# A change to a kernel

A Trainium2 kernel in raw Bass. Each change is traced through the code before it is run; then its result is given, and at the end why.

## The inputs

The reference program's inputs, by name, type and shape:

~~~text
x: float32 [8, 256, 256]
ctx_2048: float32 [8, 77, 512]
mask_BxS2_ik0: int32 [8, 77]
mask_BxS2_if0: int32 [8, 77]
L0_xattn_b: float32 [1]
L0_ffn_gate_w: float32 [256, 8]
L0_ffn_Wg: float32 [8, 256, 704]
L0_ffn_Wu: float32 [8, 256, 704]
L0_ffn_Wd: float32 [8, 704, 256]
L0_ffn_Sg: float32 [256, 352]
L0_ffn_Su: float32 [256, 352]
L0_ffn_Sd: float32 [352, 256]
L1_xattn_W_in: float32 [256, 256]
L1_xattn_b_in: float32 [256]
L1_xattn_g_res: float32 [256]
L1_xattn_g_init: float32 [512]
L1_ffn_gate_w: float32 [32, 256]
L1_ffn_e_bias: float32 [32]
L1_ffn_up_w: float32 [32, 128, 256]
L1_ffn_down_w: float32 [32, 256, 128]
L1_ffn_shared_up_w: float32 [512, 256]
L1_ffn_shared_down_w: float32 [256, 512]
~~~

## The kernel

This version passes the check below. Parts that the changes do not touch are left out, as marked.

~~~python
from contextlib import ExitStack
import numpy as np
import concourse.bass as bass
from concourse import mybir
F32 = mybir.dt.float32
BF16 = mybir.dt.bfloat16
I32 = mybir.dt.int32
U32 = mybir.dt.uint32
ALU = mybir.AluOpType
ACT = mybir.ActivationFunctionType
AX = mybir.AxisListType
P = 128
B, S, D = 8, 256, 256
NT = B * S // P
NG = NT // 4
GB = (0, 4, 8, 12, NT)
# ... lines 17 to 19 left out
E0, I0, IS0 = 8, 704, 352
IR = 64
E1 = 32
NBLK = NT * 2 + E0 - 1
WE = 4 * I0 + 6 * D
WSH = 4 * IS0 + 3 * D
SC = 4
TOPK = 6
RW = 300
RW0, TRASH0 = D + 4, NBLK * P + P
RK, RC, RT6 = D, D + 8, D + 40
# ... lines 31 to 37 stand in the diff
RSQ_SCALE = 64.0 / 9.0
CI = 0
CL = CI + P
CT = CL + 77
CT2 = CT + 77
CIO = CT2 + 512
CTC = CIO + NBLK
CJ = CTC + 2
CTR = CJ + 1
CIM = CTR + P
CLO = CIM + 16
CT6 = CLO + 64
CT0 = CT6 + NT
CWR = CT0 + NT
NC_ = CWR + 32
# ... lines 53 to 106 left out
class Lane:
    def __init__(self, e, signals):
        self.e, self.s, self.dry = e, signals, isinstance(e, Dry)
        self.count, self.met, self.order, self.copy, self.last = {}, {}, {}, None, None
    def up(self, name, key, by):
# ... lines 112 to 117 left out
        self.last = (name, *key)
        self.s.at[self.copy, name, key] = n
        return self.s.sem(home), by
    def mark(self, name, *key):
        return self.up(name, key, 1)
    def land(self, name, *key):
        return self.up(name, key, 16)
    def wait_ge(self, name, *key):
        if any(isinstance(k, int) and k < 0 for k in key):
            return
        value = self.s.at.get((self.copy, name, key), self.s.at.get((None, name, key)))
        if value is None:
            if not self.dry:
                raise KeyError((self.copy, name, key))
            return
        home = SHARED.get(name, name)
        if self.met.get(home, 0) < value:
            self.met[home] = value
            self.e.wait_ge(self.s.sem(home), value)
# ... lines 137 to 158 left out
def bc(ap, n):
    return ap.unsqueeze(len(ap.shape)).broadcast_to([*ap.shape, n])
# ... lines 161 to 171 left out
BLOCKS = (35, 36, 37, 38, NBLK)
SPLIT = EARLY + BLOCKS[0] - 3
# ... lines 174 to 176 left out
GROUP = {i: g for g in range(NR) for i in range(GB[g], GB[g + 1])}
ROWS = {n: [] for n in range(NT + 7)}
for i_ in range(NT):
    ROWS[9 + i_ if i_ < 8 else (16, 17, 17, 18)[i_ - 8] if i_ < 12 else 13 + i_ // 2].append(i_)
ROUTED = {}
# ... lines 182 to 225 left out
def build(nc, x, ctxt, vb, mask, plT, b0, gate0, w0, w0s, winT, b_in, g_res, g_init, gate1, e_bias, w1, consts, out):
# ... lines 227 to 235 left out
    with ExitStack() as st:
        def alloc(st, name, shape, dt=F32):
            return st.enter_context(nc.sbuf_tensor(name, shape, dt))
# ... lines 239 to 241 left out
        X = sb("X", [P, NT, D])
        CC = sb("CC", [P, NC_])
# ... lines 244 to 259 left out
        XT = sb("XT", [P, 2, 2, P])
# ... lines 261 to 263 left out
        PR = sb("PR", [P, 2, NT])
        SLOT = sb("SLOT", [P, 2, NT], U32)
        TAB = sb("TAB", [1, NBLK + 1], I32)
        PB = st.enter_context(nc.psum_tensor("PB", [P, 8, 512], F32))
        ident = CC[:, CI:CI + P]
        WS = sb("WS", [P, WSH])
        WK = sb("WK", [P, 5152])
# ... lines 271 to 275 left out
        ROOM = MEM[:, 23808:36904]
        CX = ROOM[0:KV, 0:4096].rearrange("k (b d) -> k b d", b=B)
        A = ROOM[:, 4096:8320]
        XNA = ROOM[:, 8320:12480].rearrange("p (t d) -> p t d", t=NT)
# ... lines 280 to 305 left out
        LG0 = WK[:, 0:128].rearrange("p (t e) -> p t e", t=NT)
        m8 = WK[:, 128:256].rearrange("p (t e) -> p t e", t=NT)
        i8 = WK[:, 256:384].bitcast(U32).rearrange("p (t e) -> p t e", t=NT)
        if_ = WK[:, 384:512].rearrange("p (t e) -> p t e", t=NT)
        A1 = WK[:, 1280:1408].rearrange("p (t e) -> p t e", t=NT)
        A2 = WK[:, 1408:1536].rearrange("p (t e) -> p t e", t=NT)
        MM = WK[:, 1536:1600].bitcast(BF16).rearrange("p (t e) -> p t e", t=NT)
        TT = WK[:, 1600:1728].rearrange("p (t e) -> p t e", t=NT)
# ... lines 314 to 316 left out
        SF = WK[:, 1752:1784].rearrange("p (k t) -> p k t", k=2)
        T1 = WK[:, 1784:1912]
        T2 = A[0:1, 256:256 + NBLK * 32].rearrange("p (i e) -> p i e", e=32)
        LOWER = WK[:, 1912:2168].rearrange("p (g e f) -> p g e f", g=4, e=8)
        PAGE_I, PAGE_S = (WK[:, a:a + 32].bitcast(I32) for a in (2316, 2348))
        PAGE_U = WK[:, 2380:2420]
        PAGE_G = WK[:, 2452:2460]
        PAGE_N, PAGE_L, PAGE_B, PAGE_V, PAGE_O, PAGE_Z, PAGE_F, PAGE_D, PAGE_E = (
            WK[:, a:a + 32].rearrange("p (g e) -> p g e", g=4)
            for a in (2420, 2460, 2492, 2524, 2556, 2588, 2620, 2652, 2684))
        PAGE_T = WK[:, 2716:2724]
        TF = WK[0:1, 2224:2224 + NBLK + 1]
        XS = WK[:, 1536:1536 + 3 * RW0].rearrange("p (a d) -> p a d", a=3)
        SGB = WK[:, 512:512 + 768]
        HB = WK[:, 3020:3020 + 1536].rearrange("p (a c) -> p a c", a=2)
        XLATE = WK[:, 4556:5068].rearrange("p (a d) -> p a d", a=2)
# ... lines 333 to 338 left out
        XR = MEM[:, 27904:27904 + NT * RW].rearrange("p (t c) -> p t c", t=NT)
        GY = MEM[:, 32704:34752].rearrange("p (a k d) -> p a k d", a=4, k=2)
        XQ = MEM[:, 34752:35776].rearrange("p (a d) -> p a d", a=4)
# ... lines 342 to 367 left out
        SCAN = MB1[:, 1424:1568].rearrange("p (a c) -> p a c", a=3)
        EV = MB1[:, 832 + 8:840 + 8]
        PAGES = EV[0:1, 5:6].bitcast(I32)
        Y6 = [MEM[:, a + 1536 * k:a + 1536 * k + 1536] for a, m in ((23808, 5), (0, 6)) for k in range(m)]
        def iota(n, m=NT):
            return CC[:, CIO:CIO + n].unsqueeze(1).broadcast_to([P, m, n])
# ... lines 374 to 380 stand in the diff
            return (packed[b // 4] >> (5 * (b % 4))) & (E1 - 1)
        def ctx_of(b):
            return "in_ctx1" if b > 1 else "in_ctx0"
        def pe_program(q):
            e = q.e
            def job_row(u):
# ... lines 387 to 389 left out
                for b in range(4):
                    t = e.matmul(PB[:, 7, b * KV:(b + 1) * KV], PLB[:, 4 * u + b, :], CC[0:KV, CT:CT + KV],
# ... lines 392 to 404 left out
            def job_dp(k):
# ... lines 406 to 408 left out
                q.wait_ge("dpa", k - 1)
                e.matmul(PB[0:KV, 7, :], CC[0:KV, CL:CL + KV], HP[:, k % 2, :, :].rearrange("k b d -> k (b d)"),
                         start=True, stop=True).then_inc(*q.mark("dp", k))
            jobs = {0: [(job_row, 0)], 1: [(job_row, 1)], 6: [(job_cnt, 0)], 7: [(job_cnt, 1)], 8: [(job_cnt, 2)],
                    10: [(job_cnt, 3)], 13: [(job_dp, 0)], 14: [(job_dp, 1)], 15: [(job_dp, 2)], 16: [(job_dp, 3)]}
            def queries(i, routed):
# ... lines 415 to 417 left out
                q.wait_ge("xtr", routed[1])
# ... lines 419 to 421 left out
                if i % 2 == 0:
# ... lines 423 to 425 left out
                    q.wait_ge("xtr", routed[0])
# ... lines 427 to 430 left out
            def scores(i):
                q.wait_ge("xt", i)
                q.wait_ge("kb", i // 2)
                q.wait_ge("s1", i - 1)
                for c in range(2):
                    t = e.matmul(PB[:, 2 + c, 0:4 * KV], XT[:, i % 2, c, :],
                                 KB[:, i // 2 % 2, c, :, :].rearrange("p h k -> p (h k)"), start=True, stop=True)
                t.then_inc(*q.mark("scores", i))
            def turn_probs(i):
                q.wait_ge("ex", i)
                q.wait_ge("pt", i - 1)
                q.wait_ge("set", "pad")
                for c in range(5):
                    t = e.transpose(PB[:, 4 + c // 4, (c % 4) * P:(c % 4 + 1) * P], SSW[:, i % 2, c * P:(c + 1) * P], ident)
                t.then_inc(*q.mark("tp", i))
            def values(i):
                q.wait_ge("pt", i)
                q.wait_ge(f"in_v{min(i // 4, 1)}")
                q.wait_ge("o1", i - 1)
                for c in range(5):
                    t = e.matmul(PB[:, 6, HEADS[c][0] * 33:(HEADS[c][-1] + 1) * 33], PT[:, c * P:(c + 1) * P],
                                 VB[:, i // 2, VCOL[c]:VCOL[c + 1]], start=(c == 0), stop=(c == 4), skip_group_check=True)
                t.then_inc(*q.mark("pv", i))
            def router_turn(i, n):
                k = i % 2
                q.wait_ge("xnb", i)
                q.wait_ge(*(("xt", min(n, NT - 1)) if k else ("kb", min(n, NT - 1) // 2)))
                q.wait_ge("xtr", i - 2)
                for c in range(2):
                    t = e.transpose(PB[:, k, 256 + c * P:256 + (c + 1) * P], XNA[:, i, c * P:(c + 1) * P], ident)
                t.then_inc(*q.mark("rt", i))
            def router(i, n):
                q.wait_ge("xtr", i)
                q.wait_ge("in_sm", 3)
                q.wait_ge("o1", min(n - 4, NT - 1))
                if n > NT + 4:
                    q.wait_ge("lgc", 0)
                for c in range(2):
# ... lines 469 to 491 stand in the diff
                    q.wait_ge(*busy[k])
            def turn_x(n, nb):
                kind, i = item(n, nb)
                src = XS[:, i % 3, :] if kind == "b" else XNA[:, i, :] if i < EARLY else XLATE[:, i % 2, :]
                if kind == "b":
                    q.wait_ge(f"xs{i % 3}", i)
# ... lines 498 to 508 stand in the diff
                    if i == 0:
                        q.wait_ge("in_dw", 1)
                    q.wait_ge("tab")
                    regs[i] = e.value_load(TAB[0:1, i:i + 1], min_val=0, max_val=E0 - 1)
                    o = up_out(n)
                    for m in range(2):
                        q.wait_ge("xtb", n)
                        q.wait_ge(f"uw{m}{i % (3 - m)}", i)
                        q.wait_ge("h", n - 2)
                        for c in range(7 - 3 * m):
                            to = (c + 8 * m) * P
                            for k in range(2):
                                t = e.matmul(o[:, to:to + P], UPW[m][i % (3 - m)][:, k, c * P:(c + 1) * P],
                                             XT[:, n % 2, k, :], start=(k == 0), stop=(k == 1))
                        t.then_inc(*q.mark(f"up{m}", n))
# ... lines 524 to 540 stand in the diff
                for g, k in steps_of(n, nb):
                    if not late and k in (1, 2, 3, 4) and n + 1 < EARLY + nb + LATE:
                        q.wait_ge("xtb", n + 1)
# ... lines 544 to 546 left out
            def down(n, nb):
                kind, i = item(n, nb)
                base, nch = 4 * IS0, 6 if kind == "b" else 3
                q.wait_ge("h", n)
                q.wait_ge("y", n - 1)
                idle(7)
                for j in range(nch):
                    m = IS0 - 2 * P if kind == "s" and j == 2 else P
                    w = (DW[:, bass.ds(regs[i], 1), j * D:(j + 1) * D].rearrange("p e c -> p (e c)") if kind == "b"
                         else WS[:, base + j * D:base + (j + 1) * D])
                    t = e.matmul(PB[:, 7, 0:D], HB[0:m, n % 2, j * P:(j + 1) * P], w[0:m, :],
                                 start=(j == 0), stop=(j == nch - 1))
                t.then_inc(*q.mark("dn", n))
            def mid(g, name, b6=2, b7=3):
# ... lines 561 to 571 left out
                if name == "wi":
                    q.wait_ge("win", 1)
                    q.wait_ge("dpa", 3)
# ... lines 575 to 606 left out
                if name == "rank":
# ... lines 608 to 613 left out
                    for i in range(4):
                        t = e.matmul(PB[:, b7, (i + 1) * 32:160], ONB[:],
                                     smb[:, i, :].unsqueeze(1).broadcast_to([P, 4 - i, 32]), start=False,
# ... lines 617 to 619 left out
                if name == "pages":
                    q.wait_ge("d2")
                    q.wait_ge("set1", "ones")
                    idle(3)
                    e.matmul(PB[:, 3, 0:P], ONF, D2, start=True, stop=True).then_inc(*q.mark("pages"))
            def block_iteration(n, nb):
                if n + 1 < EARLY + nb + LATE:
# ... lines 627 to 634 stand in the diff
            e.matmul(PB[:, 5, 0:128], TRB[:], MM.rearrange("p t e -> p (t e)"), start=True, stop=False,
                     skip_group_check=True)
            for i in range(NT):
                if i + 1 < NT:
                    e.matmul(PB[:, 5, (i + 1) * 8:128], ONB[:], MM[:, i, :].unsqueeze(1).broadcast_to([P, NT - 1 - i, 8]),
                             start=False, stop=False, skip_group_check=True)
                t = e.matmul(PB[:, 5, 128 + 8 * (i // 4):160], ONB[:],
# ... lines 642 to 651 stand in the diff
                c, g = UNITS[n]
                lo, hi = GB[g] * P, GB[g + 1] * P
                q.wait_ge("in_w1s")
# ... lines 655 to 657 left out
                for k in range(2):
                    t = e.matmul(PB[:, n % 2, 0:hi - lo], W1S[:, c, k * P:(k + 1) * P], XTA[:, k, lo:hi],
# ... lines 660 to 729 left out
            def end1(c):
# ... lines 731 to 733 left out
                for i in range(8, NT, 2):
# ... lines 735 to 743 left out
                    e.matmul(o, ident, X[:, i, :], start=False, stop=True).then_inc(*q.mark("sum", i))
            q.copies(number1, [2 * n for n in PAIRS], end1)
        def act_program(q):
# ... lines 747 to 752 left out
            def normed(i):
                q.wait_ge("norm1", (0, 1, 3, 3)[i // 4])
                q.wait_ge("tq", i - 2)
                e.activation(XN[:, i % 2, :], X[:, i, :], ACT.Identity, bias=BX[:, i:i + 1],
                             scale=R2[:, i:i + 1]).then_inc(*q.mark("xn", i))
            def turned_queries(i):
                q.wait_ge("tq", i)
                q.wait_ge("scores", i - 2)
                e.activation(XT[:, i % 2, :, :].rearrange("p c t -> p (c t)"), PB[:, 1, 0:D], ACT.Copy).then_inc(
                    *q.mark("xt", i))
                if i % 2 == 0:
# ... lines 764 to 766 left out
                    q.wait_ge("scores", 2 * b - 3)
# ... lines 768 to 772 left out
            def turned_probs(i):
                q.wait_ge("tp", i)
                q.wait_ge("pv", i - 1)
                e.activation(PT, PB[:, 4:6, :].rearrange("p u c -> p (u c)")[:, 0:5 * P], ACT.Copy).then_inc(
                    *q.mark("pt", i))
            def turned_rows(i):
                q.wait_ge("rt", i)
                q.wait_ge("lg", i - 2)
                e.activation(XTR[:, i % 2, :, :].rearrange("p c t -> p (c t)"), PB[:, i % 2, 256:512],
                             ACT.Copy).then_inc(*q.mark("xtr", i))
            def router_rows(i):
                q.wait_ge("norm2", i // 4)
                e.activation(XNA[:, i, 0:D], X[:, i, :], ACT.Identity, bias=BX[:, i:i + 1],
                             scale=RS[:, i:i + 1]).then_inc(*q.mark("xnb", i))
            def exponentials(i):
                q.wait_ge("s2", i)
                s = SS[:, i % 2, :, :]
                e.activation(s, s, ACT.Exp).then_inc(*q.mark("ex", i))
            def patches(k):
# ... lines 792 to 817 stand in the diff
                q.wait_ge("up0", n)
                q.wait_ge("h", n - 1)
                if kind == "b":
                    o = up_out(n)
                    e.activation(SGB[:, 0:5 * P], o[:, 0:5 * P], ACT.Silu)
                    e.activation(SGB[P - IR:P, 5 * P:6 * P], o[0:IR, 5 * P:6 * P], ACT.Silu).then_inc(*q.mark("sg", n))
                else:
                    bg, w = shared_banks(n, nb)[0], IS0 - 2 * P
                    e.activation(SGB[:, 0:2 * P], PB[:, bg, 0:2 * P], ACT.Silu)
                    e.activation(SGB[0:w, 2 * P:3 * P], PB[0:w, bg, 2 * P:3 * P], ACT.Silu).then_inc(*q.mark("sg", n))
            def mid(g, name, b6=2, b7=3):
                a = GB[g]
                if name in ("q1", "q2"):
                    to = XQ if name == "q1" else XR[:, a:a + 4, 0:D]
# ... lines 832 to 838 left out
                if name == "t1":
                    for h, b in ((0, b6), (1, b7)):
                        q.wait_ge("t1", g, h)
                        q.wait_ge("wi", g - 1, h)
                        e.activation(XP[h].rearrange("p j c t -> p (j c t)"), PB[:, b, :], ACT.Copy).then_inc(
# ... lines 844 to 857 left out
            def block_iteration(n, nb):
                count = EARLY + nb + LATE
                if n + 1 < count:
                    turned_x(n + 1)
                if n < count:
                    banks = (4, 5) if n >= EARLY + nb else (6, 7)
# ... lines 864 to 867 left out
                    gates(n, nb)
                    for g, name in steps:
                        if name in ("t1", "t2"):
# ... lines 871 to 880 stand in the diff
            def up1(n):
                c, g = UNITS[n]
                w = (GB[g + 1] - GB[g]) * P
# ... lines 884 to 888 left out
            def end0(c):
                nb = BLOCKS[c]
                last, count = EARLY + nb - 1, EARLY + nb + LATE
                for n in range(SPLIT, count):
# ... lines 893 to 900 left out
            def step(s, n_pairs):
# ... lines 902 to 911 left out
                if s + 1 < n_pairs:
                    q.wait_ge("bt", s + 1)
                    q.wait_ge("bu", s - 2)
                    e.activation(XTB[:, (s + 1) % 3, :, :, :].rearrange("p a k t -> p (a k t)"), PB[:, (s + 1) % 2, :],
                                 ACT.Copy).then_inc(*q.mark("bxt", s + 1))
# ... lines 917 to 923 left out
            def end1(c):
# ... lines 925 to 927 left out
                for i in range(8, NT, 2):
                    q.wait_ge("sum", i)
                    e.activation(X[:, i, :], PB[:, i // 2, 0:D], ACT.Copy).then_inc(*q.mark("end", i))
# ... lines 931 to 934 left out
        def dve_program(q):
# ... lines 936 to 975 left out
            def stats(i, name, *after):
                k = len(means) % 4
                q.wait_ge(*after)
                if len(means) > 3:
                    q.wait_ge(*means[-4])
                e.bn_stats(BNS[:, k, :], X[:, i, :]).then_inc(*q.mark(name + "_raw"))
                q.wait_ge(*q.last)
                e.bn_aggr(MV[:, i, :], BNS[:, k, :]).then_inc(*q.mark(name, i))
                means.append(q.last)
            behind = []
# ... lines 986 to 989 left out
            def finish():
                while behind:
                    tick()
            def norm_steps(g, after, first, n=1):
# ... lines 994 to 1085 left out
            jobs = {0: [(job_row, 0), (first_norm, 1)], 1: [(job_row, 1)], 2: [(job_neg,)], 3: [(job_mark, 0)],
# ... lines 1087 to 1090 left out
            def scores(i, all_):
                s = SS[:, i % 2, :, :]
                b = i // 2
                q.wait_ge("scores", i)
                q.wait_ge(*masked)
                q.wait_ge("tp", i - 2)
                e.tensor_tensor(s.rearrange("p (u h) k -> p u h k", u=2),
                                PB[:, 2:4, 0:4 * KV].rearrange("p u (h k) -> p u h k", h=4),
                                MB[:, b * KV:(b + 1) * KV].unsqueeze(1).unsqueeze(1).broadcast_to([P, 2, 4, KV]),
                                ALU.add).then_inc(*q.mark("s1", i))
# ... lines 1101 to 1103 left out
                q.wait_ge("s1", i)
                q.wait_ge("s2", i - 1)
                e.tensor_reduce(M8[:], s, AX.X, ALU.max).then_inc(*q.mark("mx", i))
            def values(i):
                po = PB[:, 6, 0:NH * 33].rearrange("p (h d) -> p h d", h=NH)
                q.wait_ge("pv", i)
                e.reciprocal(RD[:], po[:, :, DH]).then_inc(*q.mark("att_v"))
                q.wait_ge(*q.last)
                q.wait_ge("o2", i - 1)
                e.tensor_tensor(OT, po[:, :, 0:DH], RD[:].unsqueeze(2).broadcast_to([P, NH, DH]), ALU.mult).then_inc(
                    *q.mark("o1", i))
            def logits(k, lo, hi):
                q.wait_ge("lg", hi - 1)
                e.tensor_copy(LG0[:, lo:hi, :], PB[:, 6, 264 + 8 * lo:264 + 8 * hi].rearrange("p (t e) -> p t e", e=8)
                              ).then_inc(*q.mark("lgc", k))
            first_norm(0)
            finish()
            q.wait_ge("in_mask")
            e.tensor_scalar(MB, MI, -1.0, 1.0, ALU.mult, ALU.add).then_inc(*q.mark("att_v"))
            q.wait_ge(*q.last)
            q.wait_ge("in_b0")
            e.tensor_scalar(MB, MB, -1e30, B0[:, 0:1], ALU.mult, ALU.add).then_inc(*q.mark("att_v"))
# ... lines 1126 to 1234 stand in the diff
                                PAGE_E[0:1, :, :].rearrange("p g e -> p (g e)").unsqueeze(1).broadcast_to([1, NBLK, 32]),
                                ALU.is_ge).then_inc(*q.mark("l0_v"))
                q.wait_ge(*q.last)
                e.tensor_tensor(T2, T2, CC[0:1, CWR:CWR + 32].unsqueeze(1).broadcast_to([1, NBLK, 32]), ALU.mult).then_inc(
                    *q.mark("l0_v"))
                q.wait_ge(*q.last)
                e.tensor_reduce(TF[:, 0:NBLK], T2, AX.X, ALU.add)
                e.tensor_copy(TF[:, NBLK:NBLK + 1], PAGE_G[0:1, 4:5]).then_inc(*q.mark("l0_v"))
                q.wait_ge(*q.last)
                e.tensor_copy(TAB[:], TF).then_inc(*q.mark("tab"))
            scale = {}
            def late_rows(n, nb):
                kind, i = item(n, nb)
                if kind == "s" and i >= EARLY:
# ... lines 1249 to 1252 left out
            def target(n, nb):
                kind, i = item(n, nb)
                if kind == "b":
                    xs = XS[:, i % 3, :]
                    q.wait_ge(f"xs{i % 3}", i)
                    e.tensor_scalar(DT[:, i % 4, 0:1], xs[:, D:D + 1], float(-i * P), CC[:, CJ:CJ + 1], ALU.add,
                                    ALU.not_equal).then_inc(*q.mark("l0_v"))
                    q.wait_ge(*q.last)
                    e.tensor_scalar(DT[:, i % 4, 2:3], xs[:, D + 3:D + 4], DT[:, i % 4, 0:1], xs[:, D + 2:D + 3], ALU.mult,
                                    ALU.add).then_inc(*q.mark("l0_v"))
                    scale[n] = q.last
                    e.tensor_scalar(DT[:, i % 4, 1:2], CC[:, CJ:CJ + 1], float(i * P), xs[:, D + 1:D + 2], ALU.add,
                                    ALU.max).then_inc(*q.mark("l0_v"))
# ... lines 1266 to 1268 left out
            def hidden(n, nb):
# ... lines 1270 to 1288 left out
            def result(n, nb):
                kind, i = item(n, nb)
                q.wait_ge("dn", n)
                if kind == "s":
                    done = q.mark("done0") if n == EARLY + nb + LATE - 1 else q.mark("y", n)
                    e.tensor_tensor(X[:, i, :], X[:, i, :], PB[:, 7, 0:D], ALU.add).then_inc(*done)
                else:
                    q.wait_ge(f"ys{i % 2}", i - 2)
                    q.wait_ge(*scale[n])
                    e.tensor_scalar(YS[:, i % 2, :], PB[:, 7, 0:D], DT[:, i % 4, 2:3], None, ALU.mult).then_inc(
                        *q.mark("y", n))
            def block_iteration(n, nb):
                count = EARLY + nb + LATE
                if EARLY + nb <= n + 2 < count:
                    late_rows(n + 2, nb)
                if n + 1 < count:
                    target(n + 1, nb)
                if n < count:
                    if item(n, nb) == ("b", 12):
                        route_init()
# ... lines 1309 to 1314 stand in the diff
                    *q.mark(*name))
            def norm2(g, name, scale, shift, *off):
                a, b = GB[g], GB[g + 1]
# ... lines 1318 to 1321 left out
            def mid(g, name, b6=2, b7=3):
                a, b = GB[g], GB[g + 1]
                if name == "sum":
                    for i in range(4):
                        q.wait_ge(f"ga{i}", a + i)
                    if g < 3:
                        q.wait_ge("y", EARLY - 1)
                    else:
                        q.wait_ge("done0")
                    for j in range(2):
                        done = q.mark("gy", g) if j else q.mark("mid_v")
                        e.tensor_tensor(X[:, a:b, :], X[:, a:b, :], GY[:, :, j, :], ALU.add).then_inc(*done)
# ... lines 1334 to 1432 left out
            def slots(g, b7):
                a, b = GB[g], GB[g + 1]
                loc, tot = PB[:, b7, 0:128].rearrange("p (t e) -> p t e", t=4), PB[:, b7, 128:160]
                n_new, upto = SCAN[:, 0, 16:48], SCAN[:, 1, 16:48]
# ... lines 1437 to 1448 left out
                e.tensor_tensor(wide, bc(OVER, 4), CC[:, CIM:CIM + 4].unsqueeze(1).broadcast_to([P, E1, 4]),
                                ALU.is_gt).then_inc(*q.mark("mid_v"))
                q.wait_ge(*q.last)
                e.tensor_reduce(n_new, wide, AX.X, ALU.add).then_inc(*q.mark("mid_v"))
# ... lines 1453 to 1458 left out
                e.tensor_tensor(NEW, upto, n_new, ALU.subtract).then_inc(*q.mark("mid_v"))
                q.wait_ge(*q.last)
                e.tensor_scalar(NEW, NEW, float(P), EV[:, 0:1], ALU.mult, ALU.add).then_inc(*q.mark("mid_v"))
                q.wait_ge(*q.last)
                e.tensor_tensor(DELTA, NEW, DELTA, ALU.subtract).then_inc(*q.mark("mid_v"))
# ... lines 1464 to 1475 left out
            def pages_left(g):
                n_new, upto = SCAN[:, 0, 16:48], SCAN[:, 1, 16:48]
# ... lines 1478 to 1485 left out
                e.tensor_scalar(T32, upto, EV[:, 1:2], CC[:, CJ:CJ + 1], ALU.add, ALU.is_le).then_inc(*q.mark("mid_v"))
                q.wait_ge(*q.last)
                e.tensor_reduce(EV[:, 2:3], T32, AX.X, ALU.add).then_inc(*q.mark("mid_v"))
                q.wait_ge(*q.last)
                e.scalar_tensor_tensor(EV[:, 3:4], EV[:, 2:3], float(E1), EV[:, 2:3], ALU.is_lt, ALU.mult).then_inc(
# ... lines 1491 to 1494 left out
                e.scalar_tensor_tensor(EV[:, 0:1], upto[:, 31:32], float(P), EV[:, 0:1], ALU.mult, ALU.add)
                e.tensor_tensor(EV[:, 1:2], EV[:, 1:2], upto[:, 31:32], ALU.add).then_inc(*q.mark("base", g))
            def left(n, nb):
# ... lines 1498 to 1510 stand in the diff
                mid(g, name)
                if name == "left":
                    pages_left(g)
# ... lines 1514 to 1517 left out
            def number_pages():
                q.wait_ge("base", NR - 1)
                e.tensor_scalar(D2, ident, EV[:, 4:5], None, ALU.mult).then_inc(*q.mark("d2"))
            def page_experts():
# ... lines 1522 to 1525 left out
                e.scalar_tensor_tensor(pack, e4[:, :, 3], float(E1), e4[:, :, 2], ALU.mult, ALU.add).then_inc(*q.mark("l1_v"))
                for j in (1, 0):
                    q.wait_ge(*q.last)
                    e.scalar_tensor_tensor(pack, pack, float(E1), e4[:, :, j], ALU.mult, ALU.add).then_inc(*q.mark("l1_v"))
# ... lines 1530 to 1713 left out
        def sp_program(q):
# ... lines 1715 to 1751 left out
            def up_weights(i, m, nb):
                if i < nb:
# ... lines 1754 to 1757 left out
                    lo, hi = ((0, 7 * P), (7 * P, 11 * P))[m]
# ... lines 1759 to 1824 left out
            def fetch6(i, pairs):
# ... lines 1826 to 1830 left out
                upto = 6 * GB[GROUP[i] + 1] + 31
                upto = upto if upto < 112 else 2 * pairs - 1
# ... lines 1833 to 1915 left out
    for c, h, to, a, m in SPANS:
# ... lines 1917 to 1920 left out
def kernel(**inputs):
# ... lines 1922 to 1938 left out
    for name, a in given.items():
        a = np.ascontiguousarray(a)
        arrays[f"in_{name}"] = a
        args.append(nc.dram_tensor(f"in_{name}", a.shape, _mybir.dt.from_np(a.dtype), kind="ExternalInput").ap())
    args.append(nc.dram_tensor("out_x", (B, S, D), _mybir.dt.float32, kind="ExternalOutput").ap())
# ... lines 1944 to 1946 left out
~~~

## The check

Each version is built for the chip and then run in the instruction-level simulator with its race detector on. The run must end, and the outputs must be finite and agree with the reference within bounds. A version can fail by a data race, a semaphore race, a deadlock, NaN or inf, wrong values, a read of memory that it has not written, or a refusal by the build. The simulator fills memory that was never written with NaN and refuses most reads of bytes that still belong to an earlier tile.

## Change 1, to the kernel above

~~~diff
--- before.py
+++ after.py
@@ -31,7 +31,7 @@
 NB1 = (B * S * TOPK + E1 * (P - 1)) // P
 TRASH = P * P + P
 LOW = -3.0e38
-EARLY = 14
+EARLY, FILL = 14, 3
 LATE = NT - EARLY
 EPS = 1e-5
 RSQ_MAGIC = 1597463007.0
@@ -374,7 +374,9 @@
         def up_out(n):
             return PB[:, 3 * (n % 2):3 * (n % 2) + 3, :].rearrange("p b c -> p (b c)")
         def shared_banks(n, nb):
-            return (0, 2) if n >= EARLY + nb else (3 * (n % 2), 3 * (n % 2) + 1)
+            return (5, 2) if n == 0 else (0, 2) if n >= EARLY + nb else (3 * (n % 2), 3 * (n % 2) + 1)
+        def turn_place(n):
+            return PB[:, 7, D:2 * D] if n < FILL else PB[:, 6, 0:D]
         def four_experts(q, k):
             return q.e.value_load(TABE[0:1, k:k + 1], min_val=0, max_val=E1 ** 4 - 1)
         def expert(packed, b):
@@ -469,23 +471,6 @@
                     t = e.matmul(PB[:, 6, 264 + i * 8:264 + (i + 1) * 8], XTR[:, i % 2, c, :], G0[:, c, :],
                                  start=(c == 0), stop=(c == 1))
                 t.then_inc(*q.mark("lg", i))
-            routed = [-1, -1]
-            for n in range(NT + 7):
-                if 0 <= n - 1 < NT:
-                    scores(n - 1)
-                if n < NT:
-                    queries(n, routed)
-                for i in ROUTED.get(n, ()):
-                    router(i, n)
-                if 0 <= n - 3 < NT:
-                    values(n - 3)
-                if 0 <= n - 2 < NT:
-                    turn_probs(n - 2)
-                for i in ROWS.get(n - 1, ()):
-                    router_turn(i, n)
-                    routed[i % 2] = i
-                for f, k in jobs.get(n, ()):
-                    f(k)
             regs, busy = {}, {}
             def idle(k):
                 if k in busy:
@@ -498,11 +483,30 @@
                 elif i >= EARLY:
                     q.wait_ge("xl", i)
                 q.wait_ge("xtb", n - 1)
-                q.wait_ge("lgc", 1)
-                idle(6)
+                if n < FILL:
+                    q.wait_ge("dpa", 3)
+                    q.wait_ge("y", n - 2)
+                else:
+                    q.wait_ge("lgc", 1)
+                    idle(6)
+                to = turn_place(n)
                 for c in range(2):
-                    t = e.transpose(PB[:, 6, c * P:(c + 1) * P], src[:, c * P:(c + 1) * P], ident)
+                    t = e.transpose(to[:, c * P:(c + 1) * P], src[:, c * P:(c + 1) * P], ident)
                 t.then_inc(*q.mark("tx", n))
+            def shared_up(n, m, nb=NBLK):
+                q.wait_ge("xtb", n)
+                q.wait_ge("in_ws")
+                if n < FILL:
+                    q.wait_ge("s1", NT - 1)
+                    q.wait_ge("pt", NT - 1)
+                b = shared_banks(n, nb)[m]
+                for c in range(3):
+                    w = min(P, IS0 - c * P)
+                    for k in range(2):
+                        a = (2 * m + k) * IS0 + c * P
+                        t = e.matmul(PB[0:w, b, c * P:(c + 1) * P], WS[:, a:a + w], XT[:, n % 2, k, :],
+                                     start=(k == 0), stop=(k == 1))
+                t.then_inc(*q.mark(f"up{m}", n))
             def up(n, nb):
                 kind, i = item(n, nb)
                 if kind == "b":
@@ -524,17 +528,9 @@
                         if m == 0:
                             between(n, nb)
                 else:
-                    q.wait_ge("xtb", n)
-                    q.wait_ge("in_ws")
                     q.wait_ge("h", n - 1 if n >= EARLY + nb else n - 2)
-                    for m, b in enumerate(shared_banks(n, nb)):
-                        for c in range(3):
-                            w = min(P, IS0 - c * P)
-                            for k in range(2):
-                                a = (2 * m + k) * IS0 + c * P
-                                t = e.matmul(PB[0:w, b, c * P:(c + 1) * P], WS[:, a:a + w], XT[:, n % 2, k, :],
-                                             start=(k == 0), stop=(k == 1))
-                        t.then_inc(*q.mark(f"up{m}", n))
+                    for m in range(2):
+                        shared_up(n, m, nb)
                     between(n, nb)
             def between(n, nb):
                 late = n >= EARLY + nb
@@ -627,8 +623,39 @@
                     turn_x(n + 1, nb)
                 if n < EARLY + nb + LATE:
                     up(n, nb)
-            q.wait_ge("lgc", 1)
-            turn_x(0, NBLK)
+            routed = [-1, -1]
+            for n in range(NT + 7):
+                if 0 <= n - 1 < NT:
+                    scores(n - 1)
+                if n < NT:
+                    queries(n, routed)
+                if n == NT + 2:
+                    shared_up(0, 0)
+                for i in ROUTED.get(n, ()):
+                    router(i, n)
+                if 0 <= n - 3 < NT:
+                    values(n - 3)
+                if 0 <= n - 2 < NT:
+                    turn_probs(n - 2)
+                if n == NT + 2:
+                    shared_up(0, 1)
+                if n == NT + 4:
+                    shared_up(1, 1)
+                for i in ROWS.get(n - 1, ()):
+                    router_turn(i, n)
+                    routed[i % 2] = i
+                if n in (NT + 1, NT + 2):
+                    turn_x(n - NT - 1, NBLK)
+                if n == NT + 3:
+                    shared_up(1, 0)
+                if n == NT + 4:
+                    down(0, NBLK)
+                for f, k in jobs.get(n, ()):
+                    f(k)
+            turn_x(2, NBLK)
+            down(1, NBLK)
+            shared_up(2, 0)
+            q.wait_ge("h", 0)
             q.wait_ge("mm")
             q.wait_ge("trb")
             q.wait_ge("set", "onb")
@@ -642,10 +669,11 @@
                              MM[:, i, :].unsqueeze(1).broadcast_to([P, 4 - i // 4, 8]), start=False, stop=(i == NT - 1),
                              skip_group_check=True)
             t.then_inc(*q.mark("rank0"))
-            for n in range(SPLIT):
+            shared_up(2, 1)
+            turn_x(FILL, NBLK)
+            for n in range(FILL, SPLIT):
                 block_iteration(n, NBLK)
-                if n >= 1:
-                    down(n - 1, NBLK)
+                down(n - 1, NBLK)
             q.wait_ge("tab")
             number = e.value_load(TAB[0:1, NBLK:NBLK + 1], min_val=0, max_val=P)
             def up1(n):
@@ -792,26 +820,11 @@
                 q.wait_ge("dp", k)
                 e.activation(DPA[0:KV, 2 * k:2 * k + 2, :].rearrange("k b d -> k (b d)"), PB[0:KV, 7, :],
                              ACT.Copy).then_inc(*q.mark("dpa", k))
-            normed(0)
-            for n in range(NT + 7):
-                if n < NT:
-                    turned_queries(n)
-                if 0 <= n - 2 < NT:
-                    turned_probs(n - 2)
-                for i in ROWS.get(n - 1, ()):
-                    turned_rows(i)
-                if n + 1 < NT:
-                    normed(n + 1)
-                if 0 <= n - 1 < NT:
-                    exponentials(n - 1)
-                if 13 <= n < 17:
-                    patches(n - 13)
-                for i in ROWS.get(n, ()):
-                    router_rows(i)
             def turned_x(n):
                 q.wait_ge("tx", n)
+                q.wait_ge("scores", NT - 1)
                 q.wait_ge("up1", n - 2)
-                e.activation(XT[:, n % 2, :, :].rearrange("p c t -> p (c t)"), PB[:, 6, 0:D], ACT.Copy).then_inc(
+                e.activation(XT[:, n % 2, :, :].rearrange("p c t -> p (c t)"), turn_place(n), ACT.Copy).then_inc(
                     *q.mark("xtb", n))
             def gates(n, nb):
                 kind, i = item(n, nb)
@@ -871,10 +884,33 @@
                             mid(g, name, *banks)
                         if name in ("sum", "wi"):
                             mid(g, "q1" if name == "sum" else "q2")
-            turned_x(0)
+            normed(0)
+            for n in range(NT + 7):
+                if n < NT:
+                    turned_queries(n)
+                if 0 <= n - 2 < NT:
+                    turned_probs(n - 2)
+                for i in ROWS.get(n - 1, ()):
+                    turned_rows(i)
+                if n in (NT + 3, NT + 5):
+                    gates((n - NT - 3) // 2, NBLK)
+                if n == NT + 6:
+                    turned_x(2)
+                if n + 1 < NT:
+                    normed(n + 1)
+                if 0 <= n - 1 < NT:
+                    exponentials(n - 1)
+                if 13 <= n < 17:
+                    patches(n - 13)
+                for i in ROWS.get(n, ()):
+                    router_rows(i)
+                if n in (NT + 1, NT + 2):
+                    turned_x(n - NT - 1)
             q.wait_ge("pr0")
             e.activation(PR[:, 1, :], PR[:, 0, :], ACT.Exp).then_inc(*q.mark("pre"))
-            for n in range(SPLIT):
+            gates(2, NBLK)
+            turned_x(FILL)
+            for n in range(FILL, SPLIT):
                 block_iteration(n, NBLK)
             q.wait_ge("tab")
             number = e.value_load(TAB[0:1, NBLK:NBLK + 1], min_val=0, max_val=P)
@@ -1126,109 +1162,6 @@
             masked = q.last
             q.wait_ge("in_cc")
             e.tensor_copy(TRB[:], CC[:, CTR:CTR + P]).then_inc(*q.mark("trb"))
-            for n in range(NT + 7):
-                if 0 <= n - 1 < NT:
-                    scores(n - 1, n % 4 == 3 and n + 1 < NT or n % 4 == 1 and n > 8 or n == 16)
-                if 0 <= n - 4 < NT:
-                    stats(n - 4, "st", "o2", n - 4)
-                if 0 <= n - 3 < NT:
-                    values(n - 3)
-                for f, *k in jobs.get(n, ()):
-                    f(*k)
-                if n % 4 == 3 and 4 <= n < NT + 4:
-                    behind.append(norm_steps(n // 4 - 1, ("st", n - 4), False))
-                    if n > NT:
-                        finish()
-                if n == NT + 4:
-                    logits(0, 0, NT - 4)
-            for k, (lo, hi) in enumerate(((0, NT - 4), (NT - 4, NT))):
-                if k:
-                    logits(1, lo, hi)
-                q.wait_ge("lgc", k)
-                for i in range(lo, hi):
-                    t = e.max(m8[:, i, :], LG0[:, i, :])
-                t.then_inc(*q.mark("l0_v"))
-                q.wait_ge(*q.last)
-                for i in range(lo, hi):
-                    t = e.max_index(i8[:, i, :], m8[:, i, :], LG0[:, i, :])
-                t.then_inc(*q.mark("l0_v"))
-            q.wait_ge(*q.last)
-            e.tensor_copy(if_, i8).then_inc(*q.mark("l0_v"))
-            q.wait_ge(*q.last)
-            e.tensor_tensor(A1, iota(8), bc(if_[:, :, 0], 8), ALU.is_equal)
-            e.tensor_tensor(A2, iota(8), bc(if_[:, :, 1], 8), ALU.is_equal).then_inc(*q.mark("l0_v"))
-            q.wait_ge(*q.last)
-            e.tensor_tensor(MM, A1, A2, ALU.add).then_inc(*q.mark("mm"))
-            e.tensor_tensor(PR[:, 0, :], m8[:, :, 1], m8[:, :, 0], ALU.subtract).then_inc(*q.mark("pr0"))
-            q.wait_ge("pre")
-            e.tensor_scalar(PR[:, 0, :], PR[:, 1, :], 1.0, None, ALU.add).then_inc(*q.mark("l0_v"))
-            q.wait_ge(*q.last)
-            e.reciprocal(XNA[:, :, D + 2], PR[:, 0, :]).then_inc(*q.mark("l0_v"))
-            q.wait_ge(*q.last)
-            e.scalar_tensor_tensor(XNA[:, :, D + 3], PR[:, 1, :], -1.0, XNA[:, :, D + 2], ALU.add, ALU.mult).then_inc(
-                *q.mark("l0_v"))
-            PRE = PB[:, 5, 0:128].rearrange("p (t e) -> p t e", t=NT)
-            upto, before = PAGE_U[:, 8:40].rearrange("p (g e) -> p g e", g=4), PAGE_U[:, 0:32].rearrange(
-                "p (g e) -> p g e", g=4)
-            ge = T1.rearrange("p (g t e) -> p g t e", g=4, t=4)
-            def tiles(v):
-                return v.unsqueeze(2).broadcast_to([P, 4, 4, 8])
-            for v in (PAGE_U[:, 0:8], PAGE_G[:, 0:1], PAGE_F[:, 0, :]):
-                t = e.memset(v, 0.0)
-            t.then_inc(*q.mark("l0_v"))
-            q.wait_ge("rank0")
-            e.tensor_scalar(PAGE_I, PB[:, 5, 128:160], float(P - 1), None, ALU.add).then_inc(*q.mark("l0_v"))
-            q.wait_ge(*q.last)
-            e.tensor_scalar(PAGE_S, PAGE_I, 7, None, ALU.logical_shift_right).then_inc(*q.mark("l0_v"))
-            q.wait_ge(*q.last)
-            e.tensor_copy(PAGE_U[:, 8:40], PAGE_S).then_inc(*q.mark("l0_v"))
-            q.wait_ge(*q.last)
-            e.tensor_tensor(PAGE_N, upto, before, ALU.subtract).then_inc(*q.mark("l0_v"))
-            t = q.last
-            e.tensor_reduce(PAGE_G[:, 1:5], upto, AX.X, ALU.add)
-            e.tensor_scalar(PAGE_V, before, float(P), None, ALU.mult).then_inc(*q.mark("l0_v"))
-            q.wait_ge(*t)
-            e.tensor_tensor(LOWER, PAGE_N.unsqueeze(2).broadcast_to([P, 4, 8, 8]),
-                            CC[:, CLO:CLO + 64].rearrange("p (e f) -> p e f", e=8).unsqueeze(1).broadcast_to([P, 4, 8, 8]),
-                            ALU.mult).then_inc(*q.mark("l0_v"))
-            t = q.last
-            e.tensor_scalar(PAGE_Z, PAGE_N, 0.0, None, ALU.is_gt)
-            q.wait_ge(*t)
-            e.tensor_reduce(PAGE_L, LOWER, AX.X, ALU.add).then_inc(*q.mark("l0_v"))
-            q.wait_ge(*q.last)
-            e.tensor_tensor(PAGE_B, PAGE_L, bc(PAGE_G[:, 0:4], 8), ALU.add).then_inc(*q.mark("l0_v"))
-            q.wait_ge(*q.last)
-            e.scalar_tensor_tensor(PAGE_O, PAGE_B, float(P), PAGE_V, ALU.mult, ALU.subtract).then_inc(*q.mark("l0_v"))
-            t = q.last
-            e.tensor_tensor(PAGE_E, PAGE_B, PAGE_N, ALU.add)
-            q.wait_ge(*t)
-            e.tensor_copy(PAGE_F[:, 1, :], PAGE_O[:, 0, :]).then_inc(*q.mark("l0_v"))
-            for g in (1, 2):
-                q.wait_ge(*q.last)
-                e.tensor_tensor(PAGE_T, PAGE_O[:, g, :], PAGE_F[:, g, :], ALU.subtract).then_inc(*q.mark("l0_v"))
-                q.wait_ge(*q.last)
-                e.tensor_tensor(PAGE_T, PAGE_T, PAGE_Z[:, g, :], ALU.mult).then_inc(*q.mark("l0_v"))
-                q.wait_ge(*q.last)
-                e.tensor_tensor(PAGE_F[:, g + 1, :], PAGE_F[:, g, :], PAGE_T, ALU.add).then_inc(*q.mark("l0_v"))
-            q.wait_ge(*q.last)
-            e.tensor_tensor(PAGE_D, PAGE_O, PAGE_F, ALU.subtract)
-            pre = PRE.rearrange("p (g t) e -> p g t e", g=4)
-            tt0 = TT.rearrange("p (g t) e -> p g t e", g=4)
-            e.tensor_tensor(ge, pre, tiles(PAGE_V), ALU.is_ge).then_inc(*q.mark("l0_v"))
-            q.wait_ge(*q.last)
-            e.tensor_tensor(ge, ge, tiles(PAGE_D), ALU.mult)
-            e.tensor_tensor(tt0, pre, tiles(PAGE_F), ALU.add).then_inc(*q.mark("l0_v"))
-            q.wait_ge(*q.last)
-            e.tensor_tensor(tt0, tt0, ge, ALU.add).then_inc(*q.mark("l0_v"))
-            for k, a in enumerate((A1, A2)):
-                q.wait_ge(*q.last)
-                e.tensor_tensor(a, a, TT, ALU.mult).then_inc(*q.mark("l0_v"))
-                q.wait_ge(*q.last)
-                e.tensor_reduce(SF[:, k, :], a, AX.X, ALU.add).then_inc(*q.mark("l0_v"))
-            q.wait_ge(*q.last)
-            e.tensor_copy(XNA[:, :, D], SF[:, 0, :])
-            e.tensor_copy(XNA[:, :, D + 1], CC[:, CT0:CT0 + NT])
-            e.tensor_copy(SLOT[:], SF).then_inc(*q.mark("slot0"))
             def expert_table():
                 q.wait_ge("zeroed")
                 e.tensor_tensor(T2, CC[0:1, CIO:CIO + NBLK].unsqueeze(2).broadcast_to([1, NBLK, 32]),
@@ -1309,6 +1242,117 @@
                     for g, k in steps_of(n, nb):
                         mid(g, NAMES[k], *((4, 5) if n >= EARLY + nb else (6, 7)))
                     hidden(n, nb)
+            for n in range(NT + 7):
+                if 0 <= n - 1 < NT:
+                    scores(n - 1, n % 4 == 3 and n + 1 < NT or n % 4 == 1 and n > 8 or n == 16)
+                if 0 <= n - 4 < NT:
+                    stats(n - 4, "st", "o2", n - 4)
+                if 0 <= n - 3 < NT:
+                    values(n - 3)
+                for f, *k in jobs.get(n, ()):
+                    f(*k)
+                if n % 4 == 3 and 4 <= n < NT + 4:
+                    behind.append(norm_steps(n // 4 - 1, ("st", n - 4), False))
+                    if n > NT:
+                        finish()
+                        hidden(0, NBLK)
+                if n == NT + 4:
+                    logits(0, 0, NT - 4)
+            for k, (lo, hi) in enumerate(((0, NT - 4), (NT - 4, NT))):
+                if k:
+                    logits(1, lo, hi)
+                q.wait_ge("lgc", k)
+                for i in range(lo, hi):
+                    t = e.max(m8[:, i, :], LG0[:, i, :])
+                t.then_inc(*q.mark("l0_v"))
+                t = q.last
+                if k == 0:
+                    hidden(1, NBLK)
+                q.wait_ge(*t)
+                for i in range(lo, hi):
+                    t = e.max_index(i8[:, i, :], m8[:, i, :], LG0[:, i, :])
+                t.then_inc(*q.mark("l0_v"))
+                if k == 0:
+                    result(0, NBLK)
+            q.wait_ge(*q.last)
+            e.tensor_copy(if_, i8).then_inc(*q.mark("l0_v"))
+            q.wait_ge(*q.last)
+            e.tensor_tensor(A1, iota(8), bc(if_[:, :, 0], 8), ALU.is_equal)
+            e.tensor_tensor(A2, iota(8), bc(if_[:, :, 1], 8), ALU.is_equal).then_inc(*q.mark("l0_v"))
+            q.wait_ge(*q.last)
+            e.tensor_tensor(MM, A1, A2, ALU.add).then_inc(*q.mark("mm"))
+            e.tensor_tensor(PR[:, 0, :], m8[:, :, 1], m8[:, :, 0], ALU.subtract).then_inc(*q.mark("pr0"))
+            result(1, NBLK)
+            PRE = PB[:, 5, 0:128].rearrange("p (t e) -> p t e", t=NT)
+            upto, before = PAGE_U[:, 8:40].rearrange("p (g e) -> p g e", g=4), PAGE_U[:, 0:32].rearrange(
+                "p (g e) -> p g e", g=4)
+            ge = T1.rearrange("p (g t e) -> p g t e", g=4, t=4)
+            def tiles(v):
+                return v.unsqueeze(2).broadcast_to([P, 4, 4, 8])
+            for v in (PAGE_U[:, 0:8], PAGE_G[:, 0:1], PAGE_F[:, 0, :]):
+                t = e.memset(v, 0.0)
+            t.then_inc(*q.mark("l0_v"))
+            q.wait_ge("rank0")
+            e.tensor_scalar(PAGE_I, PB[:, 5, 128:160], float(P - 1), None, ALU.add).then_inc(*q.mark("l0_v"))
+            q.wait_ge(*q.last)
+            e.tensor_scalar(PAGE_S, PAGE_I, 7, None, ALU.logical_shift_right).then_inc(*q.mark("l0_v"))
+            q.wait_ge(*q.last)
+            e.tensor_copy(PAGE_U[:, 8:40], PAGE_S).then_inc(*q.mark("l0_v"))
+            q.wait_ge(*q.last)
+            e.tensor_tensor(PAGE_N, upto, before, ALU.subtract).then_inc(*q.mark("l0_v"))
+            t = q.last
+            e.tensor_reduce(PAGE_G[:, 1:5], upto, AX.X, ALU.add)
+            e.tensor_scalar(PAGE_V, before, float(P), None, ALU.mult).then_inc(*q.mark("l0_v"))
+            q.wait_ge(*t)
+            e.tensor_tensor(LOWER, PAGE_N.unsqueeze(2).broadcast_to([P, 4, 8, 8]),
+                            CC[:, CLO:CLO + 64].rearrange("p (e f) -> p e f", e=8).unsqueeze(1).broadcast_to([P, 4, 8, 8]),
+                            ALU.mult).then_inc(*q.mark("l0_v"))
+            t = q.last
+            e.tensor_scalar(PAGE_Z, PAGE_N, 0.0, None, ALU.is_gt)
+            q.wait_ge(*t)
+            e.tensor_reduce(PAGE_L, LOWER, AX.X, ALU.add).then_inc(*q.mark("l0_v"))
+            q.wait_ge(*q.last)
+            e.tensor_tensor(PAGE_B, PAGE_L, bc(PAGE_G[:, 0:4], 8), ALU.add).then_inc(*q.mark("l0_v"))
+            q.wait_ge(*q.last)
+            e.scalar_tensor_tensor(PAGE_O, PAGE_B, float(P), PAGE_V, ALU.mult, ALU.subtract).then_inc(*q.mark("l0_v"))
+            t = q.last
+            e.tensor_tensor(PAGE_E, PAGE_B, PAGE_N, ALU.add)
+            q.wait_ge(*t)
+            e.tensor_copy(PAGE_F[:, 1, :], PAGE_O[:, 0, :]).then_inc(*q.mark("l0_v"))
+            for g in (1, 2):
+                q.wait_ge(*q.last)
+                e.tensor_tensor(PAGE_T, PAGE_O[:, g, :], PAGE_F[:, g, :], ALU.subtract).then_inc(*q.mark("l0_v"))
+                q.wait_ge(*q.last)
+                e.tensor_tensor(PAGE_T, PAGE_T, PAGE_Z[:, g, :], ALU.mult).then_inc(*q.mark("l0_v"))
+                q.wait_ge(*q.last)
+                e.tensor_tensor(PAGE_F[:, g + 1, :], PAGE_F[:, g, :], PAGE_T, ALU.add).then_inc(*q.mark("l0_v"))
+            q.wait_ge(*q.last)
+            e.tensor_tensor(PAGE_D, PAGE_O, PAGE_F, ALU.subtract)
+            pre = PRE.rearrange("p (g t) e -> p g t e", g=4)
+            tt0 = TT.rearrange("p (g t) e -> p g t e", g=4)
+            e.tensor_tensor(ge, pre, tiles(PAGE_V), ALU.is_ge).then_inc(*q.mark("l0_v"))
+            q.wait_ge(*q.last)
+            e.tensor_tensor(ge, ge, tiles(PAGE_D), ALU.mult)
+            e.tensor_tensor(tt0, pre, tiles(PAGE_F), ALU.add).then_inc(*q.mark("l0_v"))
+            q.wait_ge(*q.last)
+            e.tensor_tensor(tt0, tt0, ge, ALU.add).then_inc(*q.mark("l0_v"))
+            for k, a in enumerate((A1, A2)):
+                q.wait_ge(*q.last)
+                e.tensor_tensor(a, a, TT, ALU.mult).then_inc(*q.mark("l0_v"))
+                q.wait_ge(*q.last)
+                e.tensor_reduce(SF[:, k, :], a, AX.X, ALU.add).then_inc(*q.mark("l0_v"))
+            placed = q.last
+            q.wait_ge("pre")
+            e.tensor_scalar(PR[:, 0, :], PR[:, 1, :], 1.0, None, ALU.add).then_inc(*q.mark("l0_v"))
+            q.wait_ge(*q.last)
+            e.reciprocal(XNA[:, :, D + 2], PR[:, 0, :]).then_inc(*q.mark("l0_v"))
+            q.wait_ge(*q.last)
+            e.scalar_tensor_tensor(XNA[:, :, D + 3], PR[:, 1, :], -1.0, XNA[:, :, D + 2], ALU.add, ALU.mult).then_inc(
+                *q.mark("l0_v"))
+            q.wait_ge(*placed)
+            e.tensor_copy(XNA[:, :, D], SF[:, 0, :])
+            e.tensor_copy(XNA[:, :, D + 1], CC[:, CT0:CT0 + NT])
+            e.tensor_copy(SLOT[:], SF).then_inc(*q.mark("slot0"))
             def offset(a, b, *name):
                 q.wait_ge(*q.last)
                 e.scalar_tensor_tensor(R2[:, a:b], MV[:, a:b, 0], -1.0, RS[:, a:b], ALU.mult, ALU.mult).then_inc(
@@ -1498,13 +1542,12 @@
                 for g, k in steps_of(n, nb):
                     if k == 5:
                         pages_left(g)
-            for n in range(SPLIT):
+            hidden(2, NBLK)
+            expert_table()
+            for n in range(FILL, SPLIT):
                 block_iteration(n, NBLK)
-                if n >= 1:
-                    result(n - 1, NBLK)
+                result(n - 1, NBLK)
                 left(n, NBLK)
-                if n == 0:
-                    expert_table()
             q.wait_ge("tab")
             number = e.value_load(TAB[0:1, NBLK:NBLK + 1], min_val=0, max_val=P)
             def behind_blocks(g, name):
~~~

### Trace

1. Hunks in order.
- `FILL = 3` is added.
- `shared_banks(0)` becomes (5, 2); `turn_place(n)` is bank 7 columns 256:512 for n < 3, else bank 6 columns 0:256.
- The PE attention loop moves down.
- `turn_x` waits `dpa 3` and `y n-2` for n < 3; `shared_up(n, m)` is split out, waiting `s1 15` and `pt 15` for n < 3.
- `up` calls `shared_up`.
- The PE loop now interleaves items 0 and 1, and item 2 follows it; `h 0` is awaited before the rank matmuls on bank 5.
- PE blocks start at 3.
- ACT: the loop moves; `turned_x` adds `scores 15` and reads `turn_place`; `gates(0..2)` and `turned_x(0..3)` are placed early.
- DVE: the loop moves; `hidden(0)`, `hidden(1)`, `result(0)`, `result(1)` are interleaved; the `PR` arithmetic moves later; `hidden(2)` and `expert_table` precede the blocks.

2. Schedule, NT = 16. `ROWS`: tiles 0..7 at n = 9..16, tile 8 at 16, tiles 9 and 10 at 17, tile 11 at 18, tiles 12 and 13 at 19, tiles 14 and 15 at 20.
- PE: `turn_x(0)` n=17; `shared_up(0,0)`, `values(15)`, `shared_up(0,1)`, `turn_x(1)` n=18; `shared_up(1,0)` n=19; `shared_up(1,1)`, `down(0)` n=20; then `turn_x(2)`, `down(1)`, `shared_up(2,0)`, rank, `shared_up(2,1)`, `turn_x(3)`.
- ACT: `turned_x(0)` 17, `turned_x(1)` 18, `gates(0)` 19, `gates(1)` 21, `turned_x(2)` 22.
- DVE: `hidden(0)` at 19, `hidden(1)` and `result(0)` in the k=0 pass.
- Banks: item 0 uses (5, 2), item 1 uses (3, 4), item 2 uses (0, 1).

3. Can the waits form a cycle? `down(0)` waits `h 0`, which follows `gates(0)` at ACT n=19; that needs `up0 0` (PE 18) and, before it, `turned_rows(11)` (PE 19). DVE n=19 `finish()` needs `o2 15`, downstream of `pv 15` at PE 18. `router_rows(12)` needs `norm2 3` from that `finish()`, placed before `hidden(0)`. `gates(1)` waits `h 0` and `up0 1` (PE 19). `turn_x(2)` waits `y 0`: `result(0)` follows `logits(0)`, `hidden(1)` and `dn 0`, all fed from PE work at n ≤ 20 and `gates(1)`, which follows `turned_rows(14)`, `(15)` from PE n=21. `ROUTED` is left out. The router at n > 20 waits `lgc 0`, marked at DVE n=20. The rank matmuls wait `mm`, marked before `result(1)`. The printed waits all point backwards.

4. Bank 7. Readers of bank 7 before item 0 are `patches`, closed by `dpa 3` in `turn_x(0)`. `turn_x(1)` waits `xtb 0`, the ACT read of 256:512. `down(0)` writes 0:256 after `shared_up(1,0)` waited `xtb 1`. `turn_x(2)` waits `y 0`, so the DVE read of 0:256 is complete. Is `down(1)` ordered against `turned_x(2)`? PE issues `turn_x(2)`, marking `tx 2`, then `down(1)`. ACT `turned_x(2)` waits `tx 2`, `scores 15`, `up1 0`, then reads `PB[:, 7, 256:512]`. `down(1)` waits `q.wait_ge("h", n)` = `h 1`, `q.wait_ge("y", n - 1)` = `y 0`, and `idle(7)`, then writes `PB[:, 7, 0:D]` on all 128 partitions.

5. Following those waits. `h 1` comes from `hidden(1)`, which precedes `result(0)` on DVE, so both `h 1` and `y 0` are already met once `turn_x(2)` has passed its own `y 0` wait. Neither depends on `xtb 2`. `idle(7)` waits only if `busy` holds key 7; the lines filling `busy` are not printed, and no `between` or `mid` call has been traced before this point, so the printed path leaves it at `{}`. The first PE wait on `xtb 2` is in `shared_up(2, 0)`, after `down(1)`. So `tx 2` releases ACT's read of bank 7 at the moment PE streams three matmuls into bank 7. The columns are disjoint, but the Trainium skill, page "PSUM — Partial Sum Buffer", states that two engines on one bank and quadrant collide whether they touch the same bytes or disjoint columns. This is an unordered same-bank pair.

6. The same bank again: `result(1)` on DVE reads `PB[:, 7, 0:D]` after `dn 1`. Between it and ACT's `turned_x(2)` read stands `mm`, which depends on logits, not on `xtb 2`; no printed wait orders them. That page counts read against read as a collision too. From item 3 on the turn goes to bank 6, away from `down`, and `turn_x(3)` waits `lgc 1` and `xtb 2`.

7. Banks 5, 2, 3, 4. `shared_up(0,0)` writes bank 5 after `pt 15`, the last ACT read of banks 4:6; `shared_up(0,1)` writes bank 2 after `s1 15`. Item 1 writes banks 3 and 4 under the same two waits. The rank matmuls rewrite bank 5 after `h 0`, and `gates(0)` precedes `hidden(0)` if `hidden` waits `sg`; its body is left out. Item 3 reuses banks 3 and 4 after `h 1`. Item 4 uses (0, 1) after `h 2`.

8. Banks 0 and 1 for item 2. `router_turn` writes 256:512 of both and `turned_rows(14)`, `(15)` read them at ACT n=21. `shared_up(2, m)` waits `xtb 2`, marked by a later ACT instruction at n=22; `router(15)` also waits `xtr 15` on PE. That wait closes it.

9. `XT`. `turned_x(0)` overwrites slot 0 after `scores 15`, the last attention reader. `turned_x(2)` waits `up1 0`; `turned_x(3)` waits `up1 1`. `turn_x(0)` reads `XNA[:, 0]`, written at ACT n=9 and awaited by `router_turn(0)` through `xnb 0`.

10. `WK` overlaps. `SGB` is 512:1280 and `HB` 3020:4556; routing scratch is 0:512 and 1280:2724, disjoint from both. The attention views `SS`, `SSW`, `PT`, `OT` are defined in lines left out. `gates(0)` writes `SGB` after `up0 0` only, which implies `pt 15` but not `pv 15` or `o2 15`; whether bytes are shared cannot be read off. `hidden(0)` comes after `stats(15)` waited `o2 15`.

11. `X`. `result(0)` updates `X[:, 0]`; its last ACT reader `router_rows(0)` is upstream of `dn 0`. `PR`: ACT reads slot 0 after `pr0`, and DVE rewrites it after `pre`. `SF` copies wait `placed`; `XNA[:, :, D + 2]` is read after `q.last`. `result(2)` at block n=3 waits `dn 2`, issued after `block_iteration(3)` on PE, with `h 2` marked before the DVE loop.

12. Weighing. No cycle shows in the printed waits, and values in bank 7 are column-disjoint; a `start=True` clears bits and leaves data, so the read values would survive. The fault is the pair of step 5, `down(1)` writing bank 7 while `turned_x(2)` reads it, unordered on every schedule, with step 6 second and the unseen `SGB` overlap a possibility. The forecast is a data race in the form of a PSUM bank conflict on bank 7.

Verdict before the run: it fails with a data race (chance of passing: 25 in 100).

### Result

The version failed with a data race.

~~~text
PsumBankConflict: PSUM bank conflict (core 0): Activation READ(PB) and the earlier PE WRITE(PB) both use PSUM bank 7, partitions 0-31, and nothing orders them: the earlier instruction is PE instruction #368 and engine Activation is only synchronized with PE instructions through #365.
Prior Instruction I-581 :  PE Matmult out=[dt.float32@PB_set+3584:[[4096, 128], [1, 256]]] in=[dt.float32@WS_set+1920:[[2176, 96], [1, 256]], dt.float32@WK_set+4044:[[5152, 96], [1, 128]]] start_tensor_calc=False stop_tensor_calc=True tile_size=(128, 128) tile_position=(0, 0)  update:S[s_dn]++1
Current Instruction I-18378 : ACT Activation wait:S[s_up1]>=1 out=[dt.float32@XT_set:[[512, 128], [1, 256]]] in=[dt.float32@PB_set+3840:[[4096, 128], [1, 256]], 0, 1, 0] func=ActivationFunctionType.Copy  update:S[s_xtb]++1
~~~

## Trying a fix

Step 5 found this pair: PE #368 is the last matmul of `down(1, NBLK)`, the `WS` operand of 96 rows, and the Activation copy is `turned_x(2)`, synchronized only through #365, `tx 2`. PE needs `xtb 2` before `down(1, NBLK)`; that also orders the bank 7 read of step 6.

~~~diff
--- before.py
+++ after.py
@@ -654,4 +654,5 @@
                     f(k)
             turn_x(2, NBLK)
+            q.wait_ge("xtb", 2)
             down(1, NBLK)
             shared_up(2, 0)
~~~

With `xtb 2` met, Activation has finished its read of bank 7 before `down(1)` writes there, and `dn 1` carries the order on to `result(1)`. `turned_x(2)` needs `tx 2`, `up1 0` and the earlier `gates(1)`, all fed by PE work already issued, so no cycle arises. Later banks 0, 1, 3, 4 and 6 have printed waits. The remaining risk is a second fault in left-out lines, such as `hidden` or the overlaid buffers. Chance of passing: 82 in 100.

The patched version passed the check.

The run confirms that the wait for `xtb 2` orders this pair and leaves no cycle; the patched version was not run on a chip. It cures the fault. `down(1)` gives up its overlap with Activation's copy of item 2, and the rest of the change stands. Issuing `shared_up(2, 0)`, which already waits `xtb 2`, ahead of `down(1, NBLK)` is another place to mend; no run tested it.

## Why change 1 failed

The rule that decides the case stands in the message and in the Trainium skill, "PSUM — Partial Sum Buffer": two engines on one bank and quadrant must be ordered, even on disjoint columns. Before the change, `turn_x` wrote bank 6 while `down` wrote bank 7, so the copy and `down` never met in one bank.

A chip would be harmed where the accesses overlap: that page reports a collision error and mostly wrong read data (not run).

The trace in hindsight. Step 5 decided it: no wait of `down(1)` reaches `xtb 2`. It leaned on left-out lines filling `busy`; the message settles that `idle(7)` gave no order.

Step 10 is false in "after `up0 0` only": `gates(0)` also follows `turned_x(1)`, whose `tx 1` PE marks after `values(15)`, so `pv 15` is covered. Step 12 is false in "the read values would survive": colliding readers mostly get wrong data on a chip.

Step 4's list of earlier bank 7 readers omitted the left-out readers of `job_row` and `job_cnt`; step 7 rested on the left-out `hidden`. The patched version keeps the `SGB` code, so that doubt is closed for the simulator. Step 6's pair was not reported; in the patched version it is ordered through `dn 1`.

To carry over. When a change packs a second PSUM result into free columns of a bank already in use, list every access to that bank by each engine. Check that any two accesses by different engines to one bank and 32-partition quadrant, reads included, are ordered one after the other, however far apart they are issued, since disjoint columns give no protection.
